# A change to a kernel

A Trainium2 kernel in raw Bass. Each change is traced through the code before it is run; then its result is given, and at the end why.

## The inputs

From the reference program:

~~~python
kernel_name = 'mk_seq_postln_d1_jaxref_r4_1a6f00'
~~~

The reference program's inputs, by name, type and shape:

~~~text
L0_attn_hidden_states: float32 [8, 512, 256]
L0_attn_Wq: float32 [256, 256]
L0_attn_Wk: float32 [256, 256]
L0_attn_fc1_w: float32 [16, 1]
L0_attn_fc1_b: float32 [16]
L0_attn_fc2_w: float32 [256, 16]
L0_attn_fc2_b: float32 [256]
L0_ffn_P_w: float32 [64, 256]
L0_ffn_U1: float32 [12, 64]
L0_ffn_U2: float32 [12, 64]
L0_ffn_U3: float32 [12, 64]
L0_ffn_W1: float32 [12, 256, 256]
L0_ffn_W2: float32 [12, 256, 256]
L0_ffn_b2: float32 [12, 256]
~~~

## The kernel

This version passes the check below. Parts that the changes do not touch are left out, as marked.

~~~python
from contextlib import ExitStack
import numpy as np
import concourse.bass as bass
from concourse import mybir
ALU = mybir.AluOpType
ACT = mybir.ActivationFunctionType
AX = mybir.AxisListType
ENGINE = mybir.EngineType
F32 = mybir.dt.float32
F16 = mybir.dt.float16
BF16 = mybir.dt.bfloat16
I32 = mybir.dt.int32
U32 = mybir.dt.uint32
P = 128
DIM = 256
NC = DIM // P
NSEQ, SEQ = 8, 512
TPS = SEQ // P
NT = NSEQ * TPS
INNER = 16
PAD = 32
NE = 12
NS = NE + 1
TOPK = 3
NR = 3
NM = 2
REC = 4
NREC = NE // TOPK
GROUPS = TPS * NM
EPS = 1e-5
# ... lines 31 to 34 left out
C_MASK = C_IDENT + P
C_TRI = C_MASK + P
C_PICK = C_TRI + GROUPS * NE
C_EVEC = C_PICK + GROUPS * NREC * REC
C_ONES = C_EVEC + 1
NCONST = C_ONES + 1
def shape_constants():
# ... lines 42 to 44 left out
    c = np.zeros((P, NCONST), np.float32)
    assert half == P
    c[:, C_COS:C_COS + SEQ] = np.cos(ang).T
    c[:, C_SIN:C_SIN + SEQ] = np.sin(ang).T
    c[:, C_IDENT:C_IDENT + P] = np.eye(P)
    q, k = np.arange(P)[:, None], np.arange(P)[None, :]
    c[:, C_MASK:C_MASK + P] = np.where(k > q, MASKED, 0.0)
    n = GROUPS * NE
    i, j = np.arange(n)[:, None], np.arange(n)[None, :]
# ... lines 54 to 63 stand in the diff
    return c
def build(nc, x, xT, wqkT, gate, fc2, p_w, uT, w1T, w2T, b2e, constb, constf, out):
    ctx = ExitStack()
    with ctx:
        def sb(name, shape, dt):
            return ctx.enter_context(nc.sbuf_tensor(name, shape, dt))
        def ps(name, shape, dt=F32):
            return ctx.enter_context(nc.psum_tensor(name, shape, dt))
        def sem(name):
            return ctx.enter_context(nc.semaphore(name))
        xs = sb("xs", [P, NT, DIM], F32)
        x1 = sb("x1", [P, TPS, DIM], F32)
        x1T = sb("x1T", [P, NT, 2, NC, P], F16)
        W = sb("W", [P, NM, NS, 2, NC * DIM], F16)
        xTb = sb("xTb", [P, 2, NC, SEQ], F32)
        wqk = sb("wqk", [P, NC, 4, P], F32)
# ... lines 80 to 86 stand in the diff
        uTs = sb("uTs", [64, NR * NE], F32)
        MT = sb("MT", [P, 2, NC, NR * NE], F16)
        MTf = sb("MTf", [P, NC, NR * NE], F32)
        qk = sb("qk", [P, 2, NC, SEQ], BF16)
        xcos = sb("xcos", [P, 2, NC, SEQ], BF16)
        xsin = sb("xsin", [P, 2, NC, SEQ], BF16)
        qkr = sb("qkr", [P, 2, NC, SEQ], BF16)
        expd = sb("expd", [P, 2, SEQ], BF16)
        o = sb("o", [P, 2, TPS], F32)
        hg = sb("hg", [P, TPS, PAD], F32)
        hgT = sb("hgT", [P, P], F32)
        stats = sb("stats", [P, TPS, 6], F32)
        mv = sb("mv", [P, TPS, 2], F32)
# ... lines 100 to 115 stand in the diff
        used = sb("used", [GROUPS * NE, 1], F32)
        usedb = sb("usedb", [GROUPS * NE, 1], BF16)
        rank = sb("rank", [GROUPS * NE, 1], F32)
        onehot = sb("onehot", [GROUPS * NE, GROUPS * NREC * REC], BF16)
        ids = sb("ids", [1, NT, NREC, NM, REC], I32)
        wtmp = sb("wtmp", [P, 2, NC * DIM], F32)
# ... lines 122 to 125 left out
        scale = sb("scale", [P, 3], F32)
        iscale = sb("iscale", [P, 3], F32)
        cscale = sb("cscale", [P, NR], F32)
        acc1 = sb("acc1", [P, 2, DIM], F32)
        hact = sb("hact", [P, 2, DIM], F32)
        hT = sb("hT", [P, 2, 2, NC, P], F16)
        st2 = sb("st2", [P, 2, 6], F32)
        mv2 = sb("mv2", [P, 2, 2], F32)
# ... lines 134 to 140 stand in the diff
        ld_w = sem("ld_w")
        proj_done = sem("proj_done")
        qk_copied = sem("qk_copied")
        rope_done = sem("rope_done")
        score_done = sem("score_done")
        exp_done = sem("exp_done")
# ... lines 147 to 157 stand in the diff
        z_done = sem("z_done")
        z_copied = sem("z_copied")
        ez_in = sem("ez_in")
        ez_done = sem("ez_done")
        mask_done = sem("mask_done")
        count_done = sem("count_done")
        used_done = sem("used_done")
        rank_done = sem("rank_done")
# ... lines 166 to 176 stand in the diff
        amaxa_done = sem("amaxa_done")
        scale_done = sem("scale_done")
# ... lines 179 to 184 stand in the diff
        pool_step = sem("pool_step")
        m1_done = sem("m1_done")
        m1_init = sem("m1_init")
        m1_free = sem("m1_free")
# ... lines 189 to 202 left out
        def const(col, n, rows=P):
            return cb[0:rows, col:col + n]
        def wait(eng, s, value):
            if not (isinstance(value, int) and value <= 0):
                eng.wait_ge(s, value)
        def hold(eng, s, value):
            eng.wait_ge(s, value)
# ... lines 210 to 220 stand in the diff
                step(t, t < NT, 1 <= t <= NT, t >= 2)
        def load_ids(engine, t):
            _, v = nc.values_load_multi_w_load_instructions(
                ids[0:1, t, 0, :, :].rearrange("p m r -> p (m r)"), engines=[engine], min_val=0, max_val=NE,
                skip_runtime_bounds_check_because="an id is a sum of one-hot entries times 1..12")
            return v[0:REC], v[REC:2 * REC]
        def further_groups(eng, engine, first, t, m, group):
            def nest(flag, g):
                with eng.If(flag != 0):
# ... lines 230 to 242 left out
        def _(sp):
            def load_seq(b):
                wait(sp, proj_done, 4 * (b - 1) if not isinstance(b, int) or b > 1 else 0)
                parity = b % 2
                sp.dma_start(xTb[:, bass.ds(parity, 1), :, :].rearrange("p a c n -> p (a c) n"),
                             xT[bass.ds(b, 1), :, :, :].rearrange("a p c n -> p (a c) n")).then_inc(ld_seq, 16)
                sp.dma_start(xs[:, bass.ds(b * TPS, TPS), :],
                             x[bass.ds(b, 1), :, :, :].rearrange("a t p d -> p (a t) d")).then_inc(ld_seq, 16)
            load_seq(0)
            sp.dma_start(pws[:, :, :], p_w.rearrange("k (c p) -> k c p", c=NC)).then_inc(ld_const, 16)
            sp.dma_start(uTs[:, :], uT).then_inc(ld_const, 16)
            sp.dma_start(fc2s[:, :], fc2).then_inc(ld_const, 16)
            sp.dma_start(b2s[:, :], b2e).then_inc(ld_const, 16)
            sp.wait_ge(ld_seq, 32)
            load_seq(1)
            for m, w in ((0, w1T), (1, w2T)):
                sp.dma_start(Wf[:, m * NS + 1:(m + 1) * NS, :], w.rearrange("p e n -> p e n")).then_inc(ld_w, 16)
                sp.wait_ge(ld_w, 16 * (m + 1))
            with sp.Fori(2, NSEQ) as b:
                sp.wait_ge(ld_seq, 32 * b)
                load_seq(b)
            with sp.Fori(0, NT) as t:
                sp.wait_ge(y_done, t + 1)
                sp.dma_start(out[bass.ds(t, 1), :, :].rearrange("a p d -> p (a d)"),
                             xs[:, bass.ds(t, 1), :].rearrange("p a d -> p (a d)")).then_inc(stored, 16)
            sp.wait_ge(stored, 16 * NT)
        @block.gpsimd
        def _(pool):
            steps = [0]
            def link(ins):
                steps[0] += 1
                ins.then_inc(pool_step, 1)
                pool.wait_ge(pool_step, steps[0])
            pool.memset(minus_half[:, :], -0.5).then_inc(zero_done, 1)
            pool.memset(C[:, :, :, 0:1], 0.0).then_inc(zero_done, 1)
            pool.memset(C3[:, :, :], 0.0).then_inc(zero_done, 1)
            for m in range(NM):
                pool.memset(Wf[:, m * NS, :], 0.0).then_inc(zero_done, 1)
            pool.wait_ge(zero_done, 5)
            pool.wait_ge(amax_done, 3)
            pool.partition_all_reduce(amaxa[:, :], amax[:, :], P, bass.bass_isa.ReduceOp.max).then_inc(amaxa_done, 1)
            pool.wait_ge(scale_done, 1)
# ... lines 285 to 293 stand in the diff
                    tmp = wtmp[:, i % 2, :]
                    link(pool.tensor_scalar(tmp, Wf[:, m * NS + e, :], scale[:, m:m + 1], 0.0, ALU.mult, ALU.add))
                    link(pool.tensor_copy(W[:, m, e, 0, :], tmp))
                    pool.tensor_tensor(W[:, m, e, 1, :], tmp, W[:, m, e, 0, :], ALU.subtract).then_inc(w_split, 1)
            base = steps[0]
            with pool.Fori(0, NT, 2) as t:
                for p in range(2):
                    hold(pool, mv2_done, t + p + 1)
                    pool.tensor_scalar(ve2[:, p:p + 1], mv2[:, p, 1:2], EPS, 0.0, ALU.add, ALU.add)\
                        .then_inc(pool_step, 1)
                    pool.wait_ge(pool_step, t + (base + p + 1))
                    pool.tensor_tensor(rstd2[:, p:p + 1], ve2[:, p:p + 1], minus_half[:, 0:1], ALU.pow)\
                        .then_inc(rstd2_done, 1)
        @block.scalar
        def _(act):
            act.dma_start(wqk[:, :, :, :], wqkT).then_inc(ld_const, 16)
# ... lines 310 to 349 stand in the diff
                if second:
                    act.wait_ge(hT_done, t)
                    act.activation(hT[:, 1 - p, 0, :, :].rearrange("p c n -> p (c n)"), bank[HT][:, 0:DIM], ACT.Copy,
                                   scale=ipow2[:, 0:1]).then_inc(hhi_done, 1)
                if first:
                    v, _ = load_ids(ENGINE.Activation, t)
                    act.wait_ge(m1_done, TOPK * t + 1)
                    b = MIX1[(TOPK * p) % 2]
                    act.activation(acc1[:, p, :], bank[b][:, 0:DIM], ACT.Copy,
                                   scale=C[:, t, 0, bass.ds(v[0], 1)])\
# ... lines 360 to 421 stand in the diff
                            pe.matmul(sc[:, 0:n], qkr[:, 0, c, t * P:(t + 1) * P], qkr[:, 1, c, 0:n],
# ... lines 423 to 457 stand in the diff
            mm.then_inc(M_done, 1)
            by_sequence(step)(pe)
            extras = pe.alloc_register("pe_extras")
            pe.reg_mov(extras, 0)
            def slot(where, lhs, m, e, s):
                k = 0
                for c in range(NC):
                    for hx, hw in ((0, 0), (0, 1), (1, 0)):
                        mm = pe.matmul(where[:, 0:DIM], lhs(hx, c),
# ... lines 467 to 469 left out
                mm.then_inc(s, 1)
# ... lines 471 to 480 left out
            def ffn(t, first, second, third):
# ... lines 482 to 493 left out
                if second:
                    pe.wait_ge(gelu_done, t)
                    pe.wait_ge(hlo_done, t)
                    for c in range(NC):
                        tr = pe.transpose(bank[HT][:, c * P:(c + 1) * P], hact[:, 1 - p, c * P:(c + 1) * P], identf[:, :])
                    tr.then_inc(hT_done, 1)
                if first:
                    v = loaded[t][0]
                    for j in range(TOPK):
                        if j < 2:
                            pe.wait_ge(m1_free, 2 * t + (j + 1))
                        else:
                            further(v, lambda hx, c: x1T[:, t, hx, c, :], 0, t)
# ... lines 507 to 513 stand in the diff
            def chain(s, per):
                count = [0, 0]
                def start(base):
                    count[0], count[1] = base, 0
                def link(ins, alone=False):
                    count[1] += 1
                    ins.then_inc(s, 1)
                    (hold if alone else wait)(*((dve, s, count[0] + count[1])))
                def end():
                    assert count[1] == per, count[1]
                return start, link, end
# ... lines 525 to 531 stand in the diff
                if not isinstance(b, int):
                    dve.wait_ge(score_done, TPS * b)
                cos = const(C_COS, SEQ).unsqueeze(1).to_broadcast([P, 4, SEQ])
                sin = const(C_SIN, SEQ).unsqueeze(1).to_broadcast([P, 4, SEQ])
                flat = [a[:, :, :, :].rearrange("p a c n -> p (a c) n") for a in (qk, xcos, xsin)]
                attn(dve.tensor_tensor(flat[1], flat[0], cos, ALU.mult))
                attn(dve.tensor_tensor(flat[2], flat[0], sin, ALU.mult))
# ... lines 539 to 580 stand in the diff
                        mx = dve.max(top8[:, g, :], zs[:, g, :])
                    route(mx, alone=True)
                    for g in range(n):
                        mi = dve.max_index(idx8[:, g, :], top8[:, g, :], zs[:, g, :])
                    route(mi)
                    dve.tensor_tensor(ez[:, :, :], zs[:, :, :], top8[:, :, 0:1].to_broadcast([P, n, NE]), ALU.subtract)\
                        .then_inc(ez_in, 1)
                    lanes = iota12[:, :].unsqueeze(1).to_broadcast([P, n, NE])
                    for j in range(TOPK):
# ... lines 590 to 636 stand in the diff
            for m in range(NM):
                dve.wait_ge(ld_w, 16 * (m + 1))
                dve.tensor_reduce(amax[:, m:m + 1], Wf[:, m * NS + 1:(m + 1) * NS, :], AX.XY, ALU.max,
# ... lines 640 to 642 left out
            setup(dve.tensor_scalar(pow2[:, :].bitcast(U32), amaxa[:, :].bitcast(U32), 0x7F800000, None,
                                    ALU.bitwise_and))
            setup(dve.reciprocal(ipow2[:, :], pow2[:, :]))
            setup(dve.tensor_scalar(scale[:, :], ipow2[:, :], 256.0, None, ALU.mult))
            setup(dve.tensor_scalar(iscale[:, :], pow2[:, :], 1.0 / 256.0, None, ALU.mult))
            setup(dve.memset(cscale[:, :], 1.0))
            setup(dve.tensor_copy(cscale[:, 0:1], iscale[:, 0:1]))
            setup(dve.tensor_tensor(cscale[:, 1:2], iscale[:, 1:2], pow2[:, 0:1], ALU.mult))
            dve.sem_inc(scale_done, 1)
            setup(dve.tensor_scalar(MTf[:, :, :], MTf[:, :, :], scale[:, 2:3], None, ALU.mult))
# ... lines 653 to 661 stand in the diff
                dve.scalar_tensor_tensor(sums, where[:, 0:DIM], C[:, t, m, bass.ds(e, 1)], sums, ALU.mult, ALU.add)\
                    .then_inc(s, 1)
            def further(first, sums, t, m):
                def group(v):
                    n = dve.snap(extras, min_val=0, max_val=2 * NT * NE)
                    for j in range(TOPK):
                        dve.wait_ge(ex_done, n + (j + 1))
                        dve.wait_ge(ex_free, n + (j + 1))
                        add_slot(sums, bank[EXTRA[j % 2]], t, m, v[j], ex_free)
# ... lines 671 to 674 left out
            def ffn(t, first, second, third):
# ... lines 676 to 678 left out
                if third:
                    u = t - 2
                    v = loaded.pop(u)[1]
                    sums = xs[:, u, :]
# ... lines 683 to 690 left out
                    dve.bn_stats(st2[:, p, :], sums).then_inc(dve_ffn, 1)
                    dve.wait_ge(dve_ffn, u + 1)
                    dve.bn_aggr(mv2[:, p, :], st2[:, p, :]).then_inc(mv2_done, 1)
                if second:
                    dve.wait_ge(hhi_done, t)
                    dve.scalar_tensor_tensor(hT[:, 1 - p, 1, :, :].rearrange("p c n -> p (c n)"), bank[HT][:, 0:DIM],
                                             ipow2[:, 0:1], hT[:, 1 - p, 0, :, :].rearrange("p c n -> p (c n)"),
                                             ALU.mult, ALU.subtract).then_inc(hlo_done, 1)
                if first:
                    v = loaded[t][0]
                    sums = acc1[:, p, :]
                    dve.wait_ge(m1_init, t + 1)
                    for j in (1, 2):
                        if j == 2:
                            dve.wait_ge(m1_free, 2 * t + 3)
                            further(v, sums, t, 0)
                        dve.wait_ge(m1_done, TOPK * t + (j + 1))
                        add_slot(sums, bank[MIX1[(TOPK * p + j) % 2]], t, 0, v[j], m1_free)
                if third:
                    dve.wait_ge(rstd2_done, u + 1)
                    dve.wait_ge(mv2_done, u + 1)
# ... lines 712 to 718 stand in the diff
    import ml_dtypes
    import concourse.bacc as _bacc
    from concourse import mybir as _mybir
# ... lines 722 to 731 stand in the diff
    b2e = np.zeros((P // PAD, PAD, DIM), np.float32)
    b2e[:, 1:NS] = a["L0_ffn_b2"]
    wqk = np.concatenate([a["L0_attn_Wq"], a["L0_attn_Wk"]]).T.reshape(NC, P, 4, P).transpose(1, 0, 2, 3)
    def experts(w):
        return w.transpose(2, 0, 1).reshape(NC, P, NE, DIM).transpose(1, 2, 0, 3).reshape(P, NE, NC * DIM)
    consts = np.zeros((P, P + NE), np.float32)
    consts[:, :P] = np.eye(P)
    consts[:, P:] = np.arange(NE)
    arrays = {
# ... lines 741 to 747 stand in the diff
        "w1T": experts(a["L0_ffn_W1"]),
        "w2T": experts(a["L0_ffn_W2"]),
        "b2e": b2e.reshape(P, DIM),
# ... lines 751 to 753 left out
    arrays = {"in_" + k: np.ascontiguousarray(v) for k, v in arrays.items()}
# ... lines 755 to 760 left out
~~~

## The check

Each version is built for the chip and then run in the instruction-level simulator with its race detector on. The run must end, and the outputs must be finite and agree with the reference within bounds. A version can fail by a data race, a semaphore race, a deadlock, NaN or inf, wrong values, a read of memory that it has not written, or a refusal by the build. The simulator fills memory that was never written with NaN and refuses most reads of bytes that still belong to an earlier tile.

## Change 1, to the kernel above

~~~diff
--- before.py
+++ after.py
@@ -54,10 +54,10 @@
     c[:n, C_TRI:C_TRI + n] = (i // NE == j // NE) & (i <= j)
     place = np.arange(NREC)[:, None] * TOPK + np.arange(REC)[None, :] + 1
     place[place > NE] = -1
-    pick = np.full((TPS, NM, NE, TPS, NREC, NM, REC), -1.0, np.float32)
+    pick = np.full((NM, TPS, NE, TPS, NREC, NM, REC), -1.0, np.float32)
     for t in range(TPS):
         for m in range(NM):
-            pick[t, m, :, t, :, m, :] = place
+            pick[m, t, :, t, :, m, :] = place
     c[:n, C_PICK:C_PICK + GROUPS * NREC * REC] = pick.reshape(n, -1)
     c[:n, C_EVEC] = np.arange(n) % NE + 1
     c[:, C_ONES] = 1
@@ -80,7 +80,7 @@
         cb = sb("cb", [P, NCONST], BF16)
         identf = sb("identf", [P, P], F32)
         iota12 = sb("iota12", [P, NE], F32)
-        gatew = sb("gatew", [P, 2, PAD], F32)
+        gatew = sb("gatew", [P, 2], F32)
         fc2s = sb("fc2s", [P, DIM], F32)
         b2s = sb("b2s", [P, DIM], F32)
         pws = sb("pws", [64, NC, P], F32)
@@ -100,16 +100,15 @@
         ve = sb("ve", [P, TPS], F32)
         rstd = sb("rstd", [P, TPS], F32)
         minus_half = sb("minus_half", [P, TPS], F32)
-        zs = sb("zs", [P, TPS * NR, NE], F32)
-        top8 = sb("top8", [P, TPS * NR, 8], F32)
-        idx8 = sb("idx8", [P, TPS * NR, 8], U32)
-        ez = sb("ez", [P, TPS * NR, NE], F32)
-        ez2 = sb("ez2", [P, TPS * NR, NE], F32)
-        picked = sb("picked", [P, 3, TPS * NR, NE], F32)
-        maskf = sb("maskf", [P, TPS * NR, NE], F32)
-        maskb = sb("maskb", [P, TPS, NM, NE], BF16)
-        esum = sb("esum", [P, TPS, NR], F32)
-        escale = sb("escale", [P, TPS, NR], F32)
+        zs = sb("zs", [P, NR * TPS, NE], F32)
+        top8 = sb("top8", [P, NR * TPS, 8], F32)
+        idx8 = sb("idx8", [P, NR * TPS, 8], U32)
+        ez = sb("ez", [P, NR * TPS, NE], F32)
+        ez2 = sb("ez2", [P, NR * TPS, NE], F32)
+        picked = sb("picked", [P, 3, NR * TPS, NE], BF16)
+        mask = sb("mask", [P, NR * TPS, NE], BF16)
+        esum = sb("esum", [P, NR, TPS], F32)
+        escale = sb("escale", [P, NR, TPS], F32)
         C = sb("C", [P, NT, NM, NS], F32)
         C3 = sb("C3", [P, TPS, PAD], F32)
         C3T = sb("C3T", [P, P], F32)
@@ -134,7 +133,9 @@
         ve2 = sb("ve2", [P, 2], F32)
         rstd2 = sb("rstd2", [P, 2], F32)
         bank = [ps(f"bank{i}", [P, 512]) for i in range(8)]
-        PROJ, SCORE, ROW, XPOSE, MISC = (0, 1), (2, 3), (4, 5), 6, 7
+        PROJ, SCORE, ROW, XPOSE, MISC = (0, 1), (2, 3), (4, 5), (6, 0), 7
+        HG, Z, C3S, COUNT, RANK, ID = 0, P, P + TPS * NR * NE, 400, 401, 0
+        assert C3S + P <= COUNT
         MIX1, MIX2, EXTRA, HT = (0, 1), (2, 3), (4, 5), 6
         ld_const = sem("ld_const")
         ld_seq = sem("ld_seq")
@@ -147,11 +148,14 @@
         hg_done = sem("hg_done")
         hgT_done = sem("hgT_done")
         hgT_copied = sem("hgT_copied")
-        row_done = sem("row_done")
-        row_free = sem("row_free")
+        fc_done = sem("fc_done")
+        fc_added = sem("fc_added")
+        bias_done = sem("bias_done")
+        bias_added = sem("bias_added")
         mv_done = sem("mv_done")
         rstd_done = sem("rstd_done")
         x1_done = sem("x1_done")
+        xs_copied = sem("xs_copied")
         x1T_done = sem("x1T_done")
         x1hi_done = sem("x1hi_done")
         x1lo_done = sem("x1lo_done")
@@ -166,11 +170,14 @@
         onehot_done = sem("onehot_done")
         id_done = sem("id_done")
         ids_done = sem("ids_done")
+        esum_done = sem("esum_done")
+        rank_masked = sem("rank_masked")
+        recip_done = sem("recip_done")
+        escale_done = sem("escale_done")
         C3_done = sem("C3_done")
         C3T_done = sem("C3T_done")
         C3T_copied = sem("C3T_copied")
         C_done = sem("C_done")
-        xres_done = sem("xres_done")
         M_done = sem("M_done")
         MT_done = sem("MT_done")
         amax_done = sem("amax_done")
@@ -179,6 +186,7 @@
         w_split = sem("w_split")
         zero_done = sem("zero_done")
         dve_attn = sem("dve_attn")
+        dve_norm = sem("dve_norm")
         dve_route = sem("dve_route")
         dve_setup = sem("dve_setup")
         dve_ffn = sem("dve_ffn")
@@ -210,11 +218,13 @@
             if not isinstance(value, int):
                 eng.sem_inc(held, 1)
         def by_sequence(step):
+            step(0, True, False, False)
+            step(1, True, True, False)
             def run(eng):
-                step(0, True, False)
-                with eng.Fori(1, NSEQ) as b:
-                    step(b, True, True)
-                step(NSEQ, False, True)
+                with eng.Fori(2, NSEQ) as i:
+                    step(i, True, True, True)
+                step(NSEQ, False, True, True)
+                step(NSEQ + 1, False, False, True)
             return run
         def by_tile(step):
             for t in range(NT + 2):
@@ -285,9 +295,9 @@
             pieces = [(m, e) for m in range(NM) for e in range(1, NS)]
             per = len(pieces) // NSEQ
             for s in range(NSEQ):
-                pool.wait_ge(mv_done, TPS * (s + 1))
+                pool.wait_ge(mv_done, s + 1)
                 if s:
-                    pool.wait_ge(x1_done, TPS * s)
+                    pool.wait_ge(x1_done, 2 * s)
                 link(pool.tensor_scalar(ve[:, :], mv[:, :, 1], EPS, 0.0, ALU.add, ALU.add))
                 pool.tensor_tensor(rstd[:, :], ve[:, :], minus_half[:, :], ALU.pow).then_inc(rstd_done, 1)
                 for i, (m, e) in enumerate(pieces[s * per:(s + 1) * per]):
@@ -310,40 +320,42 @@
             act.dma_start(cb[:, :], constb).then_inc(ld_const, 16)
             act.dma_start(identf[:, :], constf[:, 0:P]).then_inc(ld_const, 16)
             act.dma_start(iota12[:, :], constf[:, P:P + NE]).then_inc(ld_const, 16)
-            act.dma_start(gatew[:, :, :], gate).then_inc(ld_const, 16)
-            def step(b, attend, route):
-                s = b - 1
-                if route:
-                    act.wait_ge(hgT_done, s + 1)
-                    act.activation(hgT[:, :], bank[MISC][:, 0:P], ACT.Copy).then_inc(hgT_copied, 1)
+            act.dma_start(gatew[:, :], gate).then_inc(ld_const, 16)
+            def step(i, attend, norm, route):
+                if norm:
+                    act.wait_ge(hgT_done, i)
+                    act.activation(hgT[:, :], bank[MISC][:, HG:HG + P], ACT.Relu, bias=gatew[:, 1:2],
+                                   scale=gatew[:, 0:1]).then_inc(hgT_copied, 1)
                 if attend:
-                    if not isinstance(b, int):
-                        act.wait_ge(rope_done, b)
+                    if norm:
+                        act.wait_ge(rope_done, i)
                     for g in range(4):
-                        act.wait_ge(proj_done, 4 * b + (g + 1))
+                        act.wait_ge(proj_done, 4 * i + (g + 1))
                         act.activation(qk[:, g // 2, g % 2, :], bank[PROJ[g % 2]][:, :], ACT.Copy)\
                             .then_inc(qk_copied, 1)
                 if route:
+                    act.wait_ge(ez_in, i - 1)
+                    act.activation(ez2[:, :, :], ez[:, :, :], ACT.Exp).then_inc(ez_done, 1)
+                if attend:
+                    parity = i % 2
+                    if norm:
+                        act.wait_ge(hg_done, i)
                     for t in range(TPS):
-                        act.wait_ge(x1T_done, TPS * s + (t + 1))
-                        act.activation(x1T[:, bass.ds(TPS * s + t, 1), 0, :, :].rearrange("p a c n -> p (a c n)"),
-                                       bank[XPOSE][:, 0:DIM], ACT.Copy).then_inc(x1hi_done, 1)
-                if attend:
-                    if isinstance(b, int):
-                        parity = b % 2
-                    else:
-                        parity = b % 2
-                        act.wait_ge(hg_done, b)
-                    for t in range(TPS):
-                        act.wait_ge(score_done, TPS * b + (t + 1))
+                        act.wait_ge(score_done, TPS * i + (t + 1))
                         n = (t + 1) * P
                         act.activation(expd[:, t % 2, 0:n], bank[SCORE[t % 2]][:, 0:n], ACT.Exp, scale=float(DIM) ** -0.5,
                                        accum_out=o[:, bass.ds(parity, 1), t]).then_inc(exp_done, 1)
+                if norm:
+                    for h in range(2):
+                        act.wait_ge(x1T_done, 2 * (i - 1) + (h + 1))
+                        act.activation(x1T[:, bass.ds(TPS * (i - 1) + 2 * h, 2), 0, :, :].rearrange("p t c n -> p t (c n)"),
+                                       bank[XPOSE[h]][:, :].rearrange("p (t n) -> p t n", t=2), ACT.Copy)\
+                            .then_inc(x1hi_done, 1)
+                    act.wait_ge(x1_done, 2 * i)
+                    act.activation(xs[:, bass.ds(TPS * (i - 1), TPS), :], x1[:, :, :], ACT.Copy).then_inc(xs_copied, 1)
                 if route:
-                    act.wait_ge(ez_in, s + 1)
-                    act.activation(ez2[:, :, :], ez[:, :, :], ACT.Exp).then_inc(ez_done, 1)
-                    act.wait_ge(C3T_done, s + 1)
-                    act.activation(C3T[:, :], bank[MISC][:, 0:P], ACT.Copy).then_inc(C3T_copied, 1)
+                    act.wait_ge(C3T_done, i - 1)
+                    act.activation(C3T[:, :], bank[MISC][:, C3S:C3S + P], ACT.Copy).then_inc(C3T_copied, 1)
             by_sequence(step)(act)
             def ffn(t, first, second, third):
                 p = t % 2
@@ -360,62 +372,80 @@
                         .then_inc(m1_init, 1)
                     act.wait_ge(m1_free, 2 * t + 4)
                     act.activation(hact[:, p, :], acc1[:, p, :], ACT.Gelu).then_inc(gelu_done, 1)
-            act.wait_ge(ids_done, NSEQ)
+            act.wait_ge(ids_done, NSEQ + 1)
             act.wait_ge(C_done, NSEQ)
             by_tile(ffn)
         @block.tensor
         def _(pe):
             pe.wait_ge(ld_const, 16 * 9)
             pe.wait_ge(ld_seq, 32)
-            def step(b, attend, route):
-                s = b - 1
+            def step(i, attend, norm, route):
+                a, s = i - 1, i - 2
                 def project(g):
                     if g == 0:
-                        pe.wait_ge(ld_seq, 32 * b + 32)
-                    if not (isinstance(b, int) and g < 2):
-                        pe.wait_ge(qk_copied, 4 * b + (g - 1))
+                        pe.wait_ge(ld_seq, 32 * i + 32)
+                        if route:
+                            pe.wait_ge(x1lo_done, 2 * (s + 1))
+                    if norm or g >= 2:
+                        pe.wait_ge(qk_copied, 4 * i + (g - 1))
                     for c in range(NC):
                         mm = pe.matmul(bank[PROJ[g % 2]][:, :], wqk[:, c, g, :],
-                                       xTb[:, bass.ds(b % 2, 1), c, :].rearrange("p a n -> p (a n)"),
+                                       xTb[:, bass.ds(i % 2, 1), c, :].rearrange("p a n -> p (a n)"),
                                        start=(c == 0), stop=(c == NC - 1))
                     mm.then_inc(proj_done, 1)
-                def rows(n, lhsT, rhs, t):
-                    pe.wait_ge(row_free, n + 1)
-                    lo, hi = PAD * t, PAD * (t + 1)
-                    pe.matmul(bank[ROW[t % 2]][:, 0:DIM], lhsT[lo:hi, :], rhs[lo:hi, :],
-                              start=True, stop=True).then_inc(row_done, 1)
+                def rows(n, lhsT, rhs, done):
+                    for t in range(TPS):
+                        lo, hi = PAD * t, PAD * (t + 1)
+                        if t >= 2:
+                            pe.wait_ge(done, TPS * n + (t - 1))
+                        pe.matmul(bank[ROW[t % 2]][:, t // 2 * DIM:(t // 2 + 1) * DIM], lhsT[lo:hi, :], rhs[lo:hi, :],
+                                  start=True, stop=True).then_inc(done, 1)
+                if norm:
+                    pe.wait_ge(hg_done, a + 1)
+                    if attend and route or not attend:
+                        pe.wait_ge(ids_done, a)
+                    pe.transpose(bank[MISC][:, HG:HG + P], hg[:, :, :].rearrange("p t n -> p (t n)"), identf[:, :])\
+                        .then_inc(hgT_done, 1)
                 if route:
-                    pe.wait_ge(hg_done, s + 1)
-                    pe.wait_ge(C3T_copied, s + 1)
-                    pe.transpose(bank[MISC][:, 0:P], hg[:, :, :].rearrange("p t n -> p (t n)"), identf[:, :])\
-                        .then_inc(hgT_done, 1)
+                    pe.wait_ge(MT_done, 1)
+                    pe.wait_ge(x1lo_done, 2 * (s + 1))
+                    for t in range(TPS):
+                        zr = bank[MISC][:, Z + t * NR * NE:Z + (t + 1) * NR * NE]
+                        k = 0
+                        for c in range(NC):
+                            for hx, hm in ((0, 0), (0, 1), (1, 0)):
+                                mm = pe.matmul(zr, x1T[:, bass.ds(TPS * s + t, 1), hx, c, :].rearrange("p a n -> p (a n)"),
+                                               MT[:, hm, c, :], start=(k == 0), stop=(k == 5))
+                                k += 1
+                    mm.then_inc(z_done, 1)
                 if attend:
                     project(0)
-                if route:
-                    pe.wait_ge(hgT_copied, s + 1)
-                    for t in (0, 1):
-                        rows(2 * TPS * s + t, hgT, fc2s, t)
+                if norm:
+                    pe.wait_ge(hgT_copied, a + 1)
+                    pe.wait_ge(bias_added, 2 * a + 2)
+                    rows(a, hgT, fc2s, fc_done)
                 if attend:
                     project(1)
+                    project(2)
+                n = GROUPS * NE
                 if route:
-                    for t in (2, 3):
-                        rows(2 * TPS * s + t, hgT, fc2s, t)
+                    pe.wait_ge(mask_done, s + 1)
+                    pe.matmul(bank[MISC][0:n, COUNT:COUNT + 1], mask[:, 0:GROUPS, :].rearrange("p g e -> p (g e)"),
+                              const(C_ONES, 1), start=True, stop=True).then_inc(count_done, 1)
                 if attend:
-                    project(2)
                     project(3)
                 if route:
+                    pe.wait_ge(used_done, s + 1)
+                    pe.matmul(bank[MISC][0:n, RANK:RANK + 1], const(C_TRI, n, n), usedb[:, :], start=True, stop=True)\
+                        .then_inc(rank_done, 1)
+                    pe.wait_ge(onehot_done, s + 1)
+                    pe.matmul(bank[MISC][0:1, ID:ID + P], const(C_EVEC, 1, n), onehot[:, :], start=True, stop=True)\
+                        .then_inc(id_done, 1)
+                if attend:
+                    pe.wait_ge(rope_done, i + 1)
                     for t in range(TPS):
-                        pe.wait_ge(x1_done, TPS * s + (t + 1))
-                        pe.wait_ge(x1lo_done, TPS * s + (t + 1))
-                        for c in range(NC):
-                            tr = pe.transpose(bank[XPOSE][:, c * P:(c + 1) * P],
-                                              x1[:, t, c * P:(c + 1) * P], identf[:, :])
-                        tr.then_inc(x1T_done, 1)
-                if attend:
-                    pe.wait_ge(rope_done, b + 1)
-                    for t in range(TPS):
-                        if not (isinstance(b, int) and t < 2):
-                            pe.wait_ge(exp_done, TPS * b + (t - 1))
+                        if norm or t >= 2:
+                            pe.wait_ge(exp_done, TPS * i + (t - 1))
                         n = (t + 1) * P
                         sc = bank[SCORE[t % 2]]
                         for c in range(NC):
@@ -423,35 +453,23 @@
                                       start=(c == 0), stop=False, skip_group_check=True)
                         pe.matmul(sc[:, t * P:n], const(C_IDENT, P), const(C_MASK, P),
                                   start=False, stop=True, skip_group_check=True).then_inc(score_done, 1)
+                if norm:
+                    for h in range(2):
+                        pe.wait_ge(x1_done, 2 * a + (h + 1))
+                        if h and attend:
+                            pe.wait_ge(qk_copied, 4 * i + 3)
+                        for t in range(2):
+                            for c in range(NC):
+                                tr = pe.transpose(bank[XPOSE[h]][:, t * DIM + c * P:t * DIM + (c + 1) * P],
+                                                  x1[:, 2 * h + t, c * P:(c + 1) * P], identf[:, :])
+                        tr.then_inc(x1T_done, 1)
                 if route:
-                    pe.wait_ge(MT_done, 1)
-                    pe.wait_ge(x1lo_done, TPS * s + (TPS + 1))
-                    for t in range(TPS):
-                        zr = bank[MISC][:, 128 + t * NR * NE:128 + (t + 1) * NR * NE]
-                        k = 0
-                        for c in range(NC):
-                            for hx, hm in ((0, 0), (0, 1), (1, 0)):
-                                mm = pe.matmul(zr, x1T[:, bass.ds(TPS * s + t, 1), hx, c, :].rearrange("p a n -> p (a n)"),
-                                               MT[:, hm, c, :], start=(k == 0), stop=(k == 5))
-                                k += 1
-                    mm.then_inc(z_done, 1)
-                    n = GROUPS * NE
-                    pe.wait_ge(mask_done, s + 1)
-                    pe.matmul(bank[MISC][0:n, 0:1], maskb[:, :, :, :].rearrange("p t m e -> p (t m e)"),
-                              const(C_ONES, 1), start=True, stop=True).then_inc(count_done, 1)
-                    pe.wait_ge(used_done, s + 1)
-                    pe.matmul(bank[MISC][0:n, 0:1], const(C_TRI, n, n), usedb[:, :], start=True, stop=True)\
-                        .then_inc(rank_done, 1)
-                    pe.wait_ge(onehot_done, s + 1)
-                    pe.matmul(bank[MISC][0:1, 0:P], const(C_EVEC, 1, n), onehot[:, :], start=True, stop=True)\
-                        .then_inc(id_done, 1)
-                    pe.wait_ge(ids_done, s + 1)
                     pe.wait_ge(C3_done, s + 1)
-                    pe.transpose(bank[MISC][:, 0:P], C3[:, :, :].rearrange("p t n -> p (t n)"), identf[:, :])\
+                    pe.transpose(bank[MISC][:, C3S:C3S + P], C3[:, :, :].rearrange("p t n -> p (t n)"), identf[:, :])\
                         .then_inc(C3T_done, 1)
-                    pe.wait_ge(C3T_copied, s + 2)
-                    for t in range(TPS):
-                        rows(2 * TPS * s + (TPS + t), C3T, b2s, t)
+                    pe.wait_ge(C3T_copied, s + 1)
+                    pe.wait_ge(fc_added, 2 * (s + 2) if norm else 2 * NSEQ)
+                    rows(s, C3T, b2s, bias_done)
             for c in range(NC):
                 mm = pe.matmul(bank[MISC][:, c * NR * NE:(c + 1) * NR * NE], pws[:, c, :], uTs[:, :],
                                start=True, stop=True)
@@ -507,7 +525,7 @@
                             pe.wait_ge(m1_init, t + 1)
                         slot(bank[MIX1[(TOPK * p + j) % 2]], lambda hx, c: x1T[:, t, hx, c, :], 0, v[j], m1_done)
             pe.wait_ge(w_split, NM * NE)
-            pe.wait_ge(row_free, 2 * TPS * NSEQ + 2)
+            pe.wait_ge(bias_added, 2 * NSEQ + 4)
             by_tile(ffn)
         @block.vector
         def _(dve):
@@ -525,7 +543,8 @@
             setup_start, setup, _ = chain(dve_setup, 0)
             setup_start(0)
             attn_start, attn, attn_end = chain(dve_attn, 2)
-            route_start, route, route_end = chain(dve_route, 18)
+            norm_start, norm_link, norm_end = chain(dve_norm, 1)
+            route_start, route, route_end = chain(dve_route, 6)
             def rope(b):
                 attn_start(2 * b)
                 dve.wait_ge(qk_copied, 4 * b + 4)
@@ -539,42 +558,25 @@
                 dve.tensor_tensor(qkr[:, :, 0, :], xcos[:, :, 0, :], xsin[:, :, 1, :], ALU.subtract)
                 dve.tensor_tensor(qkr[:, :, 1, :], xcos[:, :, 1, :], xsin[:, :, 0, :], ALU.add).then_inc(rope_done, 1)
                 attn_end()
-            def step(b, attend, do_route):
-                s = b - 1
+            def row_add(i, done, added):
+                for h in range(2):
+                    tiles = xs[:, bass.ds(TPS * i, TPS), :].rearrange("p (u v) d -> p v u d", v=2)[:, h, :, :]
+                    dve.wait_ge(done, TPS * i + (h + 3))
+                    dve.tensor_tensor(tiles, bank[ROW[h]][:, :].rearrange("p (u d) -> p u d", u=2), tiles, ALU.add)\
+                        .then_inc(added, 1)
+            def step(i, attend, norm, do_route):
+                a, s = i - 1, i - 2
+                n, m = NR * TPS, GROUPS * NE
+                if norm:
+                    norm_start(a)
+                    dve.wait_ge(exp_done, TPS * i)
+                    dve.tensor_copy(hg[:, :, :], o[:, bass.ds((i + 1) % 2, 1), :].rearrange("p a t -> p (a t)")
+                                    .unsqueeze(2).to_broadcast([P, TPS, PAD])).then_inc(hg_done, 1)
                 if do_route:
-                    route_start(18 * s)
-                    dve.wait_ge(exp_done, TPS * b)
-                    sums = o[:, bass.ds((b + 1) % 2, 1), :].rearrange("p a t -> p (a t)")\
-                        .unsqueeze(2).to_broadcast([P, TPS, PAD])
-                    w, bias = (gatew[:, i, :].unsqueeze(1).to_broadcast([P, TPS, PAD]) for i in (0, 1))
-                    route(dve.tensor_tensor(hg[:, :, :], sums, w, ALU.mult))
-                    route(dve.tensor_tensor(hg[:, :, :], hg[:, :, :], bias, ALU.add))
-                    dve.tensor_scalar(hg[:, :, :], hg[:, :, :], 0.0, None, ALU.max).then_inc(hg_done, 1)
-                    for t in range(TPS):
-                        xt = xs[:, bass.ds(TPS * s + t, 1), :].rearrange("p a d -> p (a d)")
-                        dve.wait_ge(row_done, 2 * TPS * s + (t + 1))
-                        dve.tensor_tensor(xt, bank[ROW[t % 2]][:, 0:DIM], xt, ALU.add).then_inc(row_free, 1)
-                        hold(dve, row_free, 2 * TPS * s + (t + 3))
-                        route(dve.bn_stats(stats[:, t, :], xt), alone=True)
-                        dve.bn_aggr(mv[:, t, :], stats[:, t, :]).then_inc(mv_done, 1)
-                if attend:
-                    rope(b)
-                if do_route:
-                    dve.wait_ge(mv_done, TPS * s + TPS)
-                    dve.wait_ge(rstd_done, s + 1)
-                    for t in range(TPS):
-                        xt = xs[:, bass.ds(TPS * s + t, 1), :].rearrange("p a d -> p (a d)")
-                        dve.tensor_scalar(x1[:, t, :], xt, mv[:, t, 0:1], rstd[:, t:t + 1], ALU.subtract, ALU.mult)\
-                            .then_inc(x1_done, 1)
-                    for t in range(TPS):
-                        dve.wait_ge(x1hi_done, TPS * s + (t + 1))
-                        tile = x1T[:, bass.ds(TPS * s + t, 1), :, :, :]
-                        dve.tensor_tensor(tile[:, :, 1, :, :].rearrange("p a c n -> p (a c n)"), bank[XPOSE][:, 0:DIM],
-                                          tile[:, :, 0, :, :].rearrange("p a c n -> p (a c n)"), ALU.subtract)\
-                            .then_inc(x1lo_done, 1)
-                    n = TPS * NR
+                    route_start(6 * s)
                     dve.wait_ge(z_done, s + 1)
-                    dve.tensor_scalar(zs[:, :, :].rearrange("p g e -> p (g e)"), bank[MISC][:, 128:128 + n * NE],
+                    dve.tensor_scalar(zs[:, :, :].rearrange("p (r t) e -> p t r e", r=NR),
+                                      bank[MISC][:, Z:Z + n * NE].rearrange("p (t r e) -> p t r e", t=TPS, r=NR),
                                       iscale[:, 2:3], None, ALU.mult).then_inc(z_copied, 1)
                     hold(dve, z_copied, s + 1)
                     for g in range(n):
@@ -590,47 +592,82 @@
                         pick = dve.tensor_tensor(picked[:, j, :, :], lanes, idx8[:, :, j:j + 1].to_broadcast([P, n, NE]),
                                                  ALU.is_equal)
                     route(pick)
-                    route(dve.tensor_tensor(maskf[:, :, :], picked[:, 0, :, :], picked[:, 1, :, :], ALU.add))
-                    route(dve.tensor_tensor(maskf[:, :, :], maskf[:, :, :], picked[:, 2, :, :], ALU.add))
-                    dve.tensor_copy(maskb[:, :, :, :], maskf[:, :, :].rearrange("p (t r) e -> p t r e", t=TPS)[:, :, 0:NM, :])\
-                        .then_inc(mask_done, 1)
-                    m = GROUPS * NE
+                    route(dve.tensor_tensor(mask[:, :, :], picked[:, 0, :, :], picked[:, 1, :, :], ALU.add))
+                    dve.tensor_tensor(mask[:, :, :], mask[:, :, :], picked[:, 2, :, :], ALU.add).then_inc(mask_done, 1)
+                if norm:
+                    row_add(a, fc_done, fc_added)
+                    hold(dve, fc_added, 2 * (a + 1))
+                    for t in range(TPS):
+                        xt = xs[:, bass.ds(TPS * a + t, 1), :].rearrange("p a d -> p (a d)")
+                        st = dve.bn_stats(stats[:, t, :], xt)
+                    norm_link(st, alone=True)
+                    for t in range(TPS):
+                        ag = dve.bn_aggr(mv[:, t, :], stats[:, t, :])
+                    ag.then_inc(mv_done, 1)
+                    norm_end()
+                if do_route:
                     dve.wait_ge(count_done, s + 1)
-                    route(dve.tensor_scalar(used[:, :], bank[MISC][0:m, 0:1], 1.0, None, ALU.min))
+                    route(dve.tensor_scalar(used[:, :], bank[MISC][0:m, COUNT:COUNT + 1], 1.0, None, ALU.min))
                     dve.tensor_copy(usedb[:, :], used[:, :]).then_inc(used_done, 1)
+                    dve.wait_ge(ez_done, s + 1)
+                    dve.wait_ge(mask_done, s + 1)
+                    route(dve.tensor_tensor(ez2[:, :, :], ez2[:, :, :], mask[:, :, :], ALU.mult))
+                    dve.tensor_reduce(esum[:, :, :].rearrange("p r t -> p (r t)"), ez2[:, :, :], AX.X, ALU.add)\
+                        .then_inc(esum_done, 1)
                     dve.wait_ge(rank_done, s + 1)
-                    route(dve.tensor_tensor(rank[:, :], bank[MISC][0:m, 0:1], used[:, :], ALU.mult))
+                    dve.tensor_tensor(rank[:, :], bank[MISC][0:m, RANK:RANK + 1], used[:, :], ALU.mult)\
+                        .then_inc(rank_masked, 1)
+                    dve.wait_ge(esum_done, s + 1)
+                    dve.reciprocal(esum[:, :, :], esum[:, :, :]).then_inc(recip_done, 1)
+                    dve.wait_ge(rank_masked, s + 1)
                     dve.tensor_scalar(onehot[:, :], const(C_PICK, GROUPS * NREC * REC, m), rank[:, 0:1], None,
                                       ALU.is_equal).then_inc(onehot_done, 1)
-                    dve.wait_ge(ez_done, s + 1)
-                    route(dve.tensor_tensor(ez2[:, :, :], ez2[:, :, :], maskf[:, :, :], ALU.mult))
-                    route(dve.tensor_reduce(esum[:, :, :].rearrange("p t r -> p (t r)"), ez2[:, :, :], AX.X, ALU.add))
-                    route(dve.reciprocal(esum[:, :, :], esum[:, :, :]))
-                    route(dve.tensor_tensor(escale[:, :, :], esum[:, :, :],
-                                            cscale[:, :].unsqueeze(1).to_broadcast([P, TPS, NR]), ALU.mult))
-                    route(dve.tensor_tensor(ez[:, :, :], ez2[:, :, :],
-                                            escale[:, :, :].rearrange("p t r -> p (t r)").unsqueeze(2)
-                                            .to_broadcast([P, n, NE]), ALU.mult))
-                    weights = ez[:, :, :].rearrange("p (t r) e -> p t r e", t=TPS)
-                    dve.tensor_copy(C3[:, :, 1:NS], weights[:, :, NM, :]).then_inc(C3_done, 1)
+                    dve.wait_ge(recip_done, s + 1)
+                    dve.tensor_tensor(escale[:, :, :], esum[:, :, :], cscale[:, :].unsqueeze(2).to_broadcast([P, NR, TPS]),
+                                      ALU.mult).then_inc(escale_done, 1)
+                if attend:
+                    rope(i)
+                if norm:
+                    dve.wait_ge(rstd_done, a + 1)
+                    if do_route:
+                        dve.wait_ge(xs_copied, a)
+                    for t in range(TPS):
+                        xt = xs[:, bass.ds(TPS * a + t, 1), :].rearrange("p a d -> p (a d)")
+                        x1t = dve.tensor_scalar(x1[:, t, :], xt, mv[:, t, 0:1], rstd[:, t:t + 1], ALU.subtract, ALU.mult)
+                        if t % 2:
+                            x1t.then_inc(x1_done, 1)
+                if do_route:
+                    dve.wait_ge(escale_done, s + 1)
+                    weights = ez2[:, :, :].rearrange("p (r t) e -> p t r e", r=NR)
+                    scales = escale[:, :, :].rearrange("p r t -> p t r").unsqueeze(3).to_broadcast([P, TPS, NR, NE])
+                    dve.tensor_tensor(C3[:, :, 1:NS], weights[:, :, NM, :], scales[:, :, NM, :], ALU.mult)\
+                        .then_inc(C3_done, 1)
+                    for k in range(NM):
+                        ck = dve.tensor_tensor(C[:, bass.ds(TPS * s, TPS), k, 1:NS], weights[:, :, k, :],
+                                               scales[:, :, k, :], ALU.mult)
+                    ck.then_inc(C_done, 1)
                     dve.wait_ge(id_done, s + 1)
                     dve.tensor_copy(ids[0:1, bass.ds(TPS * s, TPS), :, :, :].rearrange("p t g m r -> p (t g m r)"),
-                                    bank[MISC][0:1, 0:P]).then_inc(ids_done, 1)
-                    dve.tensor_copy(C[:, bass.ds(TPS * s, TPS), :, 1:NS], weights[:, :, 0:NM, :]).then_inc(C_done, 1)
-                    for t in range(TPS):
-                        xt = xs[:, bass.ds(TPS * s + t, 1), :].rearrange("p a d -> p (a d)")
-                        dve.wait_ge(row_done, 2 * TPS * s + (TPS + t + 1))
-                        dve.tensor_tensor(xt, bank[ROW[t % 2]][:, 0:DIM], x1[:, t, :], ALU.add).then_inc(row_free, 1)
+                                    bank[MISC][0:1, ID:ID + P]).then_inc(ids_done, 1)
+                if norm:
+                    for h in range(2):
+                        dve.wait_ge(x1hi_done, 2 * a + (h + 1))
+                        tiles = x1T[:, bass.ds(TPS * a + 2 * h, 2), :, :, :].rearrange("p t l c n -> p t l (c n)")
+                        dve.tensor_tensor(tiles[:, :, 1, :], bank[XPOSE[h]][:, :].rearrange("p (t n) -> p t n", t=2),
+                                          tiles[:, :, 0, :], ALU.subtract).then_inc(x1lo_done, 1)
+                if do_route:
+                    dve.wait_ge(xs_copied, s + 1)
+                    row_add(s, bias_done, bias_added)
                     route_end()
-            dve.sem_inc(row_free, 2)
+            dve.sem_inc(bias_added, 4)
+            dve.sem_inc(ids_done, 1)
             dve.sem_inc(m1_free, 2)
             dve.sem_inc(m2_free, 2)
             dve.sem_inc(ex_free, 1)
-            dve.sem_inc(x1lo_done, 1)
             dve.sem_inc(hlo_done, 1)
-            dve.sem_inc(C3T_copied, 1)
             dve.wait_ge(ld_const, 16 * 9)
-            step(0, True, False)
+            step(0, True, False, False)
+            step(1, True, True, False)
             dve.wait_ge(M_done, 1)
             setup(dve.tensor_copy(MTf[:, :, :].rearrange("p c n -> p (c n)"), bank[MISC][:, 0:NC * NR * NE]))
             dve.tensor_reduce(amax[:, 2:3], MTf[:, :, :], AX.XY, ALU.max, apply_absolute_value=True).then_inc(amax_done, 1)
@@ -653,9 +690,10 @@
             setup(dve.tensor_copy(MT[:, 0, :, :], MTf[:, :, :]))
             dve.tensor_tensor(MT[:, 1, :, :], MTf[:, :, :], MT[:, 0, :, :], ALU.subtract).then_inc(MT_done, 1)
             dve.wait_ge(zero_done, 5)
-            with dve.Fori(1, NSEQ) as b:
-                step(b, True, True)
-            step(NSEQ, False, True)
+            with dve.Fori(2, NSEQ) as i:
+                step(i, True, True, True)
+            step(NSEQ, False, True, True)
+            step(NSEQ + 1, False, False, True)
             extras = dve.alloc_register("dve_extras")
             dve.reg_mov(extras, 0)
             def add_slot(sums, where, t, m, e, s):
@@ -712,7 +750,7 @@
                     dve.tensor_scalar(xs[:, u, :], xs[:, u, :], mv2[:, p, 0:1], rstd2[:, p:p + 1], ALU.subtract, ALU.mult)\
                         .then_inc(y_done, 1)
             dve.wait_ge(C_done, NSEQ)
-            dve.wait_ge(row_free, 2 * TPS * NSEQ + 2)
+            dve.wait_ge(bias_added, 2 * NSEQ + 4)
             by_tile(ffn)
 _OUT = (NSEQ, SEQ, DIM)
 def kernel(**inputs):
@@ -722,10 +760,10 @@
     from concourse.bass_utils import run_bass_kernel_spmd as _run
     a = {k: np.asarray(v) for k, v in inputs.items()}
     x = a["L0_attn_hidden_states"]
-    gate = np.zeros((2, PAD), np.float32)
-    gate[0, :INNER] = a["L0_attn_fc1_w"][:, 0]
-    gate[1, :INNER] = a["L0_attn_fc1_b"]
-    gate[1, INNER] = 1
+    gate = np.zeros((P // PAD, PAD, 2), np.float32)
+    gate[:, :INNER, 0] = a["L0_attn_fc1_w"][:, 0]
+    gate[:, :INNER, 1] = a["L0_attn_fc1_b"]
+    gate[:, INNER, 1] = 1
     fc2 = np.zeros((P // PAD, PAD, DIM), np.float32)
     fc2[:, :INNER] = a["L0_attn_fc2_w"].T
     fc2[:, INNER] = a["L0_attn_fc2_b"]
@@ -741,7 +779,7 @@
         "x": x.reshape(NSEQ, TPS, P, DIM),
         "xT": x.reshape(NSEQ, SEQ, NC, P).transpose(0, 3, 2, 1),
         "wqkT": wqk,
-        "gate": np.broadcast_to(gate, (P, 2, PAD)),
+        "gate": gate.reshape(P, 2),
         "fc2": fc2.reshape(P, DIM),
         "p_w": a["L0_ffn_P_w"],
         "uT": np.concatenate([a["L0_ffn_U1"], a["L0_ffn_U2"], a["L0_ffn_U3"]]).T,
~~~

### Trace

1. The diff, hunk by hunk.
 - `pick` is reordered to (m, t), in `shape_constants`.
 - `gatew` shrinks to [P, 2].
 - The routing buffers become r-major. `picked` and `mask` are BF16, and `maskf`/`maskb` go.
 - `XPOSE` becomes banks (6, 0). Bank 7 (`MISC`) is divided by HG, Z, C3S, COUNT, RANK and ID.
 - New semaphores: `fc_done`, `fc_added`, `bias_done`, `bias_added`, `xs_copied`, `esum_done`, `rank_masked`, `recip_done`, `escale_done`, `dve_norm`. `row_done`, `row_free` and `xres_done` go.
 - `by_sequence` peels steps 0 and 1, loops over 2..7, then runs 8 and 9.
 - Pool waits `mv_done` s+1 and `x1_done` 2s.
 - ACT, PE and DVE steps gain a separate `norm` for sequence i-1, while `route` is for i-2.
 - DVE initial increments change, and its `step(1, True, True, False)` now stands before setup.
 - The final waits use `bias_added`. The host `gate` array becomes [P, 2].

2. Constants and layout. With r-major groups, `mask[:, 0:GROUPS, :]` holds r = 0, 1 over four t, so row index (m, t, e) matches the new `pick`. C_TRI works per block of 12 and is unaffected. Bank 7: HG is 0..127, Z is 128..271 (4*3*12 = 144), C3S is 272..399, COUNT 400, RANK 401, all below 512. This closes.

3. The gate. Transposed `hg` has partition (t, i), so `bias=gatew[:, 1:2]`, `scale=gatew[:, 0:1]` are per-partition operands from the (4, 32, 2) array reshaped to (128, 2). Entry INNER gives relu(0*o + 1) = 1, the row that multiplies the fc2 bias. The Trainium skill's ScalarE page gives func(scale * in + bias) with [128, 1] pointers. Values agree.

4. Row-add counts. `bias_added` starts at 4. PE norm waits 2a+2: 2 at i=1, 4 at i=2, 6 at i=3, the last needing sequence 0's two bias adds from step 2. `bias_added` ends at 4 + 16 = 20 = 2*8 + 4, matching the final wait. Bias rows wait `fc_added` 2(s+2) = 2i, which norm in step i supplies; step 9 asks for 16, reached at step 8. These close.

5. `ids_done` starts at 1. PE at i=2 waits 1, at i=3 waits 2 (sequence 0 copied), at i=8 waits 7. ACT's final wait is 9 = 1 + 8. Counts close. The route chain has mx, mi, pick, first mask add, used and ez2: 6, equal to `chain(dve_route, 6)`. The norm chain has 1.

6. Is bank 0 safe as second XPOSE? PE waits `qk_copied` 4i+3 before h=1, so group 2's copy from bank 0 is done. `project(0)` waits `x1lo_done` 2(i-1) when `route`, covering the preceding step. At i=1 no norm precedes it. Closed.

7. DVE startup, run by hand. After the semaphore increments and `dve.wait_ge(ld_const, 16 * 9)` it executes `step(0, True, False, False)`, then `step(1, True, True, False)`, and only afterwards `dve.wait_ge(M_done, 1)` and the setup chain. Step 0 is rope(0): PE projects four groups, ACT copies them, `rope_done` becomes 1, scores run, `exp_done` reaches 4.

8. DVE step 1, norm, a=0. It waits `exp_done` 4, writes `hg`, `hg_done` is 1. PE waits `hg_done` 1 and skips the `ids_done` wait, since attend is true and route false. It transposes, ACT copies, PE passes `bias_added` 2 and writes the rows. DVE adds them, takes statistics, and `ag.then_inc(mv_done, 1)` gives `mv_done` = 1. rope(1) needs `qk_copied` 8, which PE and ACT supply: ACT's `rope_done` 1 is already met, and `project(2)`, `project(3)` need only ACT copies. DVE then reaches `dve.wait_ge(rstd_done, a + 1)`, i.e. 1.

9. Who increments `rstd_done`? Pool, by `pool.tensor_tensor(rstd[:, :], ve[:, :], minus_half[:, :], ALU.pow).then_inc(rstd_done, 1)` inside `for s in range(NSEQ)`. Ahead of that loop, in the same Pool program, stand `pool.wait_ge(amax_done, 3)`, `partition_all_reduce`, and `pool.wait_ge(scale_done, 1)`. The diff leaves them there.

10. Who increments `amax_done` and `scale_done`? The M part comes from DVE setup: `dve.tensor_reduce(amax[:, 2:3], MTf[:, :, :], ...).then_inc(amax_done, 1)`, after `dve.wait_ge(M_done, 1)`. The other `amax` reductions, over m, are in the same DVE setup, and `dve.sem_inc(scale_done, 1)` follows them. All stand behind step 1 in DVE's stream. The initial `sem_inc` lines printed give nothing to `rstd_done`, `amax_done` or `scale_done`.

11. Could another path raise `rstd_done` to 1? The printed lines show one incrementing instruction, on Pool. The cycle is DVE waits `rstd_done` 1, Pool waits `amax_done` 3, DVE must leave step 1 to supply it. In the earlier version DVE ran only step 0, with no norm, before setup, so rstd was first wanted in the loop after `scale_done`. The move of sequence 0's norm ahead of setup creates the cycle, whatever the timing.

12. Second fault on the same move. PE writes M to `bank[MISC][:, c * NR * NE:...]`, columns 0..71, before its steps. PE's step 1 transposes `hg` into columns 0..127 of the same bank, before DVE's `tensor_copy` of columns 0..71 after step 1. The `fc_done` chain orders that copy after the overwrite, so `MTf` would hold gate sums: finite but wrong. It lies behind the block of step 11.

13. Third place. From i=2 PE writes z into bank 7 straight after the `hg` transpose, while ACT reads columns 0..127 of that bank. The Trainium skill's PSUM page treats two engines on one bank and quadrant as a collision even at disjoint columns. DVE's ids copy against the C3 transpose is alike. Step 2 is never reached, since DVE never finishes step 1 and `MT_done` is never raised.

14. Is anything certain to fail before the block? In steps 0 and 1, bank 7 sees M, then the transpose by the same engine, then ACT's copy; ROW halves written by different row tiles are separated by `pe.wait_ge(done, TPS * n + (t - 1))`. ACT waits on `x1T_done`, PE on `x1_done`, both behind DVE's wait. Nothing earlier shows. Ranking: the DVE–Pool cycle is met first and on every schedule; the overwritten M and bank-7 overlaps come later. The forecast is a deadlock at `rstd_done` 1.

Verdict before the run: it deadlocks (chance of passing: 2 in 100).

### Result

The version deadlocked.

~~~text
DeadlockException: Deadlock detected!
simulate(): machine quiescent with 31 timeline(s) still parked — deadlock:
  core 0 I-133: parked on SemWait { wait: SyncWait { sync_type: semaphore, id: 143, ant_name: Some("amax_done"), wait_mode: sem_ge_imm, wait_value: Some(3), wait_reg: None }, receive_overhead_ns: 35 }
  core 0 I-1490: parked on SemWait { wait: SyncWait { sync_type: semaphore, id: 117, ant_name: Some("x1_done"), wait_mode: sem_ge_imm, wait_value: Some(1), wait_reg: None }, receive_overhead_ns: 29 }
  core 0 I-31086: parked on SemWait { wait: SyncWait { sync_type: semaphore, id: 116, ant_name: Some("rstd_done"), wait_mode: sem_ge_imm, wait_value: Some(1), wait_reg: None }, receive_overhead_ns: 7 }
[cut]
~~~

## Trying a fix

Steps 9 to 11 found it: `rstd_done` 1 (I-31086) and `amax_done` 3 (I-133) are the two sides; `x1_done` 1 (I-1490) waits behind. DVE's step 1 moves behind setup, which also cures step 12. Two waits separate the bank 7 accesses of step 13.

~~~diff
--- before.py
+++ after.py
@@ -409,4 +409,6 @@
                 if route:
                     pe.wait_ge(MT_done, 1)
+                    if norm:
+                        pe.wait_ge(hgT_copied, a + 1)
                     pe.wait_ge(x1lo_done, 2 * (s + 1))
                     for t in range(TPS):
@@ -466,4 +468,5 @@
                 if route:
                     pe.wait_ge(C3_done, s + 1)
+                    pe.wait_ge(ids_done, s + 2)
                     pe.transpose(bank[MISC][:, C3S:C3S + P], C3[:, :, :].rearrange("p t n -> p (t n)"), identf[:, :])\
                         .then_inc(C3T_done, 1)
@@ -668,5 +671,4 @@
             dve.wait_ge(ld_const, 16 * 9)
             step(0, True, False, False)
-            step(1, True, True, False)
             dve.wait_ge(M_done, 1)
             setup(dve.tensor_copy(MTf[:, :, :].rearrange("p c n -> p (c n)"), bank[MISC][:, 0:NC * NR * NE]))
@@ -691,4 +693,5 @@
             dve.tensor_tensor(MT[:, 1, :, :], MTf[:, :, :], MT[:, 0, :, :], ALU.subtract).then_inc(MT_done, 1)
             dve.wait_ge(zero_done, 5)
+            step(1, True, True, False)
             with dve.Fori(2, NSEQ) as i:
                 step(i, True, True, True)
~~~

Setup needs only M, the weights and Pool's reduction, so Pool passes `scale_done` before DVE asks for `rstd_done` 1. `hg_done` 1 now follows the copy of M. The added counts are reachable: `hgT_copied` reaches i in step i, and `ids_done` reaches s + 2 from its initial 1 without the C3 transpose. The risk left is a race or wrong value in steps 2 to 9, which never ran; a pass is likelier than not. Chance of passing: 77 in 100.

The patched version passed the check.

The run confirms that the build finishes with right values once DVE's step 1 follows setup and the two bank 7 waits are added; the patched version was not run on a chip. The patch cures the cycle and the overwrite of M. It gives up the overlap of sequence 0's norm with setup, of z with ACT's `hgT` copy, and of the ids copy with the C3 transpose. No run tested those two bank 7 waits alone, so their need is not proven.

## Why change 1 failed

The rule that decides comes from the code: an engine's program passes no wait early, and no other printed line increments `rstd_done`. Before change 1 the same Pool order was safe, because DVE ran only step 0, without a norm, before setup. A chip would hang on the same cycle; the Trainium skill's page on debugging hangs lists unsatisfiable semaphore waits as a cause (not run).

The trace in hindsight. Steps 9 to 11 decided it and hold. Recounted: `bias_added` 4 + 16 = 20, M in 2 * 36 = 72 columns, z in 144. Step 10 leans on left-out lines for the increments of the two reductions over m, but those reductions, the printed `MTf` reduction and the printed `dve.sem_inc(scale_done, 1)` all stand behind step 1 in DVE's program, which closes the cycle. The deadlock left steps 12 and 13 untested, and no run shows either fault by itself.

To carry over. When a pipeline step is moved ahead of one-time setup on one engine, list each wait in that step and check that the engine that satisfies it does not itself first wait, directly or through another engine, for that setup.
